# A change to a kernel

A Trainium2 kernel in raw Bass. Each change is traced through the code before it is run; then its result is given, and at the end why.

## The inputs

The reference program's inputs, by name, type and shape:

~~~text
x: float32 [64, 128, 128]
ctx_1024: float32 [64, 77, 128]
fside_BxSxS2_0: float32 [64, 128, 77]
mask_BxSxS2_ff0: float32 [64, 128, 77]
L0_attn_w_qkv: float32 [384, 128]
L0_attn_w_swiglu: float32 [256, 128]
L0_attn_w_out: float32 [128, 128]
L0_xattn_Wq: float32 [128, 128]
L0_xattn_bq: float32 [128]
L0_xattn_Wk: float32 [128, 128]
L0_xattn_bk: float32 [128]
L0_xattn_Wv: float32 [128, 128]
L0_xattn_bv: float32 [128]
L0_xattn_Wo: float32 [128, 128]
L0_xattn_bo: float32 [128]
L0_ffn_router_w: float32 [8, 128]
L0_ffn_expert_bias: float32 [8]
L0_ffn_w1: float32 [8, 256, 128]
L0_ffn_w3: float32 [8, 256, 128]
L0_ffn_w2: float32 [8, 128, 256]
L0_ffn_sw1: float32 [2, 256, 128]
L0_ffn_sw3: float32 [2, 256, 128]
L0_ffn_sw2: float32 [2, 128, 256]
L1_attn_W_in: float32 [128, 512]
L1_attn_b_in: float32 [512]
L1_attn_conv_w: float32 [256, 1, 4]
L1_attn_conv_b: float32 [256]
L1_attn_x_proj_w: float32 [256, 48]
L1_attn_dt_proj_w: float32 [16, 256]
L1_attn_dt_bias: float32 [256]
L1_attn_A_log: float32 [256, 16]
L1_attn_D_param: float32 [256]
L1_attn_W_out: float32 [256, 128]
L1_attn_b_out: float32 [128]
L1_xattn_Wq: float32 [128, 1024]
L1_xattn_bq: float32 [1024]
L1_xattn_Wk: float32 [128, 1024]
L1_xattn_bk: float32 [1024]
L1_xattn_Wv: float32 [128, 1024]
L1_xattn_bv: float32 [1024]
L1_xattn_Wo: float32 [1024, 128]
L1_xattn_bo: float32 [128]
L1_xattn_ln_gamma: float32 [128]
L1_xattn_ln_beta: float32 [128]
L1_ffn_w_gate: float32 [512, 128]
L1_ffn_w_up: float32 [512, 128]
L1_ffn_w_down: float32 [128, 512]
~~~

## The kernel

This version passes the check below. Parts that the changes do not touch are left out, as marked.

~~~python
from contextlib import ExitStack
import numpy as np
import concourse.bass as bass
from concourse import mybir
F32 = mybir.dt.float32
BF16 = mybir.dt.bfloat16
U32 = mybir.dt.uint32
ALU = mybir.AluOpType
ACT = mybir.ActivationFunctionType
AX = mybir.AxisListType
ds = bass.ds
B, T, D = 64, 128, 128
# ... lines 13 to 29 left out
        self.sem = sem
        self.per_pass = per_pass
    def at(self, done, k):
        return done * self.per_pass + k
def behind(i, n):
    return not isinstance(i, int) or i >= n
# ... lines 36 to 43 left out
        self.own, self.own_ctx = [], ExitStack()
# ... lines 45 to 49 left out
        self.own, self.own_ctx = [], ExitStack()
# ... lines 51 to 113 left out
def phase_aft(core):
    nc = core.nc
    x = core.x
    with ExitStack() as ctx:
# ... lines 118 to 142 left out
        v_ps = ps("a_v_ps", [128, GB, 128])
# ... lines 144 to 147 left out
        o_ps = v_ps
# ... lines 149 to 156 left out
        k_ready = sig("a_k_ready")
        q_ready = sig("a_q_ready")
        v_ready = sig("a_v_ready")
# ... lines 160 to 181 left out
        def on(g):
            return 0 <= g < NG
# ... lines 184 to 244 left out
        def _(act):
# ... lines 246 to 256 left out
            def copy_xnT(g):
                act.wait_ge(x_turned.sem, x_turned.at(g, 1))
                if g >= 2:
                    act.wait_ge(v_ready.sem, v_ready.at(g - 2, 1))
                nc.scalar.activation(xnT[:, g % 2, :], turn_ps[:, :], ACT.Copy).then_inc(xnT_ready.sem, 1)
            def square_k(g):
                act.wait_ge(k_ready.sem, k_ready.at(g, 1))
# ... lines 264 to 298 left out
            def copy_yT(g):
# ... lines 300 to 302 left out
                nc.scalar.activation(yT[:, :], turn_ps[:, :], ACT.Copy).then_inc(yT_ready.sem, 1)
# ... lines 304 to 328 left out
        def _(dve):
            def weigh(g):
                dve.wait_ge(w_ready.sem, w_ready.at(g, 1))
                dve.wait_ge(v_ready.sem, v_ready.at(g, 1))
                if g >= 1:
                    dve.wait_ge(kvsum_ready.sem, kvsum_ready.at(g - 1, 1))
                nc.vector.tensor_tensor(w_kv[:, 1, :, :], w_kv[:, 0, :, :], v_ps[:, :, :],
# ... lines 336 to 381 left out
        def _(pe):
# ... lines 383 to 397 left out
            def project_k(g):
# ... lines 399 to 401 left out
                project(g, k_ps, 1, k_ready)
# ... lines 403 to 406 left out
            def project_v(g):
# ... lines 408 to 411 left out
                project(g, v_ps, 2, v_ready)
# ... lines 413 to 471 left out
def phase_cross0(core):
    nc = core.nc
    x = core.x
    heads, dk, quads = 16, 8, 4
    per = heads // quads
    slots, v_slots = 5, 6
    with ExitStack() as ctx:
# ... lines 479 to 492 left out
        k_own = sb("b_k_own", [128, slots, per, S2])
        v_own = sb("b_v_own", [S2, v_slots, per * 128])
        p = sb("b_p", [128, slots, heads, S2])
        pT = sb("b_pT", [S2, per, quads, 128])
# ... lines 497 to 499 left out
        s_ps = ps("b_s_ps", [128, quads, 512])
        turn_ps = ps("b_turn_ps", [128, 2, 512])
        in_ps = ps("b_in_ps", [128, 512])
        c_ps = ps("b_c_ps", [128, 512])[:, 0:128]
        xT_ps, q_ps, k_ps = in_ps[:, 384:512], in_ps[:, 0:128], in_ps[:, 128:128 + S2]
        v_ps = in_ps[0:S2, 256:384]
        y_ps = s_ps[:, quads - 1, 384:512]
        scores = s_ps[:, :, 0:per * S2].rearrange("p r (j s) -> p r j s", s=S2)
        prepared = sig("b_prepared", 2)
# ... lines 509 to 516 left out
        k_ready = sig("b_k_ready")
        v_ready = sig("b_v_ready")
# ... lines 519 to 525 left out
        p_turned = sig("b_p_turned", per)
        pT_ready = sig("b_pT_ready", per)
        mixed = sig("b_mixed", per)
        cT_ready = sig("b_cT_ready")
        y_ready = sig("b_y_ready")
        x_steps = sig("b_x_steps", 2)
        def on(i, k):
            return not isinstance(i, int) or 0 <= i + k < B
        def around(eng, step):
            for i in range(-6, B + 1):
                step(i, i % slots)
        block = ctx.enter_context(nc.Block())
        @block.sync
        def _(sp):
            def load(i, s):
                if behind(i, 1):
                    sp.wait_ge(loaded.sem, loaded.at(i, 0))
                if behind(i, slots):
                    sp.wait_ge(projected.sem, projected.at(i - slots, 1))
                sp.dma_start(ctxT[:, s, :], core.ins["ctxT"][:, ds(i, 1), :].rearrange("p a s -> p (a s)")
                             ).then_inc(loaded.sem, 16)
                if behind(i, slots):
                    sp.wait_ge(side_ready.sem, side_ready.at(i - slots, 1))
                for n, name in enumerate(("fside", "mask")):
                    sp.dma_start(side[:, s, n, :], core.ins[name][ds(i, 1), :, :].rearrange("a t s -> (a t) s")
                                 ).then_inc(loaded.sem, 16)
            for i in range(B):
                load(i, i % slots)
            clear_spent(core, sp)
            sp.wait_ge(core.landed["m"].sem, core.landed["m"].value)
            sp.wait_ge(core.filled.sem, core.filled.value)
        @block.gpsimd
        def _(pool):
            def lower(i, s):
                pool.wait_ge(top_ready.sem, top_ready.at(i, 1))
                nc.gpsimd.tensor_tensor(p[:, s, :, :], p[:, s, :, :],
                                        top[:, s, :].unsqueeze(2).broadcast_to([128, heads, S2]),
                                        ALU.subtract).then_inc(lowered.sem, 1)
            def divide(i, s):
                pool.wait_ge(norm_steps.sem, norm_steps.at(i, 2))
                nc.gpsimd.tensor_tensor(p[:, s, :, :], p[:, s, :, :],
                                        norm[:, s, :].unsqueeze(2).broadcast_to([128, heads, S2]),
                                        ALU.mult).then_inc(p_normed.sem, 1)
            def add_side(i, s):
                pool.wait_ge(loaded.sem, loaded.at(i, 48))
                if behind(i, slots):
                    pool.wait_ge(biased.sem, biased.at(i - slots, 1))
                nc.gpsimd.tensor_tensor(side_sum[:, s, :], side[:, s, 0, :], side[:, s, 1, :],
                                        ALU.add).then_inc(side_ready.sem, 1)
            def add_bo(i, s):
                pool.wait_ge(x_normed.sem, x_normed.at(i, 1))
                nc.gpsimd.tensor_tensor(x[:, ds(i, 1), :].rearrange("p a d -> p (a d)"), xs[:, s, :],
                                        core.w["b_bo"][:, :], ALU.add).then_inc(bo_added.sem, 1)
            def step(i, s):
                if on(i, 3):
                    lower(i + 3, (s + 3) % slots)
                if on(i, 2):
                    divide(i + 2, (s + 2) % slots)
                if on(i, 5):
                    add_side(i + 5, s)
                    add_bo(i + 5, s)
            around(pool, step)
        @block.scalar
        def _(act):
            def normalise(i, s):
                if isinstance(i, int) and i == 0:
                    act.wait_ge(prepared.sem, prepared.at(0, 1))
                if behind(i, slots):
                    act.wait_ge(x_turned.sem, x_turned.at(i - slots, 1))
                    act.wait_ge(bo_added.sem, bo_added.at(i - slots, 1))
                nc.scalar.activation(xs[:, s, :], x[:, ds(i, 1), :].rearrange("p a d -> p (a d)"), ACT.Identity,
                                     bias=shift[:, ds(i, 1)],
                                     scale=core.rstd[:, ds(i, 1)]).then_inc(x_normed.sem, 1)
            def copy_xT(i, s):
                act.wait_ge(x_turned.sem, x_turned.at(i, 1))
                if behind(i, slots):
                    act.wait_ge(projected.sem, projected.at(i - slots, 1))
                nc.scalar.activation(xT[:, s, :], xT_ps, ACT.Copy).then_inc(xT_ready.sem, 1)
            def copy_q(i, s):
                act.wait_ge(projected.sem, projected.at(i, 1))
                if behind(i, slots):
# ... lines 607 to 612 stand in the diff
            def copy_p(i, s, j):
                act.wait_ge(p_turned.sem, p_turned.at(i, j + 1))
                if behind(i, 1):
                    act.wait_ge(mixed.sem, mixed.at(i - 1, j + 1))
                nc.scalar.activation(pT[:, j, :, :], turn_ps[0:S2, j % 2, :].rearrange("p (r t) -> p r t", t=128),
                                     ACT.Copy).then_inc(pT_ready.sem, 1)
            def copy_c(i, s):
                act.wait_ge(mixed.sem, mixed.at(i, per))
                if behind(i, slots):
                    act.wait_ge(y_ready.sem, y_ready.at(i - slots, 1))
                nc.scalar.activation(cT[:, s, :], c_ps, ACT.Identity,
                                     bias=core.w["b_bv"][:, 0:1]).then_inc(cT_ready.sem, 1)
            def step(i, s):
                if on(i, 6):
                    normalise(i + 6, (s + 1) % slots)
                if on(i, 5):
                    copy_xT(i + 5, s)
                for j in range(per):
                    if on(i, 0):
# ... lines 632 to 637 stand in the diff
                    copy_c(i, s)
            around(act, step)
            root_of_spread(core, act, "b")
        @block.vector
        def _(dve):
            nc.vector.scalar_tensor_tensor(shift[:, :], core.mean[:, :], -1.0, core.rstd[:, :],
                                           ALU.mult, ALU.mult).then_inc(prepared.sem, 1)
            nc.vector.memset(v_own[:, :, :], 0.0).then_inc(prepared.sem, 1)
            def keys(i, s):
                dve.wait_ge(q_ready.sem, q_ready.at(i, 1))
                if behind(i, slots):
                    dve.wait_ge(scored.sem, scored.at(i - slots, 1))
                nc.vector.scalar_tensor_tensor(
# ... lines 651 to 664 stand in the diff
                if behind(i, slots):
                    dve.wait_ge(p_turned.sem, p_turned.at(i - slots, per))
                nc.vector.tensor_tensor(
                    p[:, s, :, :].rearrange("p (r j) s -> p r j s", r=quads), scores,
                    side_sum[:, s, :].unsqueeze(1).unsqueeze(1).broadcast_to([128, quads, per, S2]),
                    ALU.add).then_inc(biased.sem, 1)
                dve.wait_ge(biased.sem, biased.at(i, 1))
                nc.vector.tensor_reduce(top[:, s, :], p[:, s, :, :], AX.X, ALU.max).then_inc(top_ready.sem, 1)
            def sums(i, s):
                dve.wait_ge(exped.sem, exped.at(i, 1))
                nc.vector.tensor_reduce(norm[:, s, :], p[:, s, :, :], AX.X, ALU.add).then_inc(norm_steps.sem, 1)
                dve.wait_ge(norm_steps.sem, norm_steps.at(i, 1))
                nc.vector.reciprocal(norm[:, s, :], norm[:, s, :]).then_inc(norm_steps.sem, 1)
            def leave(i, s):
                dve.wait_ge(y_ready.sem, y_ready.at(i, 1))
                dve.wait_ge(bo_added.sem, bo_added.at(i, 1))
                here = x[:, ds(i, 1), :].rearrange("p a d -> p (a d)")
                nc.vector.tensor_tensor(here, y_ps, here, ALU.add).then_inc(x_steps.sem, 1)
                dve.wait_ge(x_steps.sem, x_steps.at(i, 1))
                nc.vector.bn_stats(core.stats[:, ds(i, 1), :].rearrange("p a s -> p (a s)"),
                                   here).then_inc(x_steps.sem, 1)
            def step(i, s):
                if on(i, 3):
                    bias_max(i + 3, (s + 3) % slots)
                if on(i, -1):
                    leave(i - 1, (s - 1) % slots)
                if on(i, 2):
# ... lines 692 to 698 stand in the diff
        @block.tensor
        def _(pe):
            def turn_x(i, s):
# ... lines 702 to 707 stand in the diff
                pe.wait_ge(loaded.sem, loaded.at(i, 48))
                nc.tensor.matmul(q_ps, core.w["b_wq"][:, :], xT[:, s, :], start=True, stop=True)
                nc.tensor.matmul(k_ps, core.w["b_wk"][:, :], ctxT[:, s, :], start=True, stop=True)
                nc.tensor.matmul(v_ps, ctxT[:, s, :], core.w["b_wv"][:, :],
                                 start=True, stop=True).then_inc(projected.sem, 1)
            def score(i, s):
                pe.wait_ge(q_ready.sem, q_ready.at(i, 1))
                pe.wait_ge(k_ready.sem, k_ready.at(i, 1))
                if behind(i, 1):
                    pe.wait_ge(biased.sem, biased.at(i - 1, 1))
                if behind(i, 5):
                    pe.wait_ge(x_steps.sem, x_steps.at(i - 5, 1))
                for r in range(quads):
                    rows = slice(32 * r, 32 * r + 32)
                    last = nc.tensor.matmul(s_ps[:, r, 0:per * S2], qT[rows, s, :],
                                            k_own[rows, s, :, :].rearrange("p j s -> p (j s)"),
                                            start=True, stop=True)
                last.then_inc(scored.sem, 1)
            def turn_p(i, s, j):
                if j == 0:
                    pe.wait_ge(p_normed.sem, p_normed.at(i, 1))
                if j >= 2:
                    pe.wait_ge(pT_ready.sem, pT_ready.at(i, j - 1))
                elif behind(i, 1):
                    pe.wait_ge(pT_ready.sem, pT_ready.at(i - 1, j + 3))
                for r in range(quads):
                    last = nc.tensor.transpose(turn_ps[0:S2, j % 2, r * 128:(r + 1) * 128],
                                               p[:, s, per * r + j, :], core.ident[:, :])
                last.then_inc(p_turned.sem, 1)
            def mix(i, s, j):
                if j == 0:
                    pe.wait_ge(v_ready.sem, v_ready.at(i, 1))
                    if behind(i, 1):
                        pe.wait_ge(cT_ready.sem, cT_ready.at(i - 1, 1))
                pe.wait_ge(pT_ready.sem, pT_ready.at(i, j + 1))
                for r in range(quads):
                    cols = slice(32 * r, 32 * r + 32)
                    first = 32 * r + (128 - dk) * j
                    last = nc.tensor.matmul(c_ps[cols, :], v_own[:, i % v_slots, first:first + 32], pT[:, j, r, :],
                                            start=(j == 0), stop=(j == per - 1))
                last.then_inc(mixed.sem, 1)
            def project_out(i, s):
                pe.wait_ge(cT_ready.sem, cT_ready.at(i, 1))
                if on(i, 4):
                    pe.wait_ge(biased.sem, biased.at(i + 4, 1))
                else:
                    pe.wait_ge(x_steps.sem, x_steps.at(i - 1, 1))
                nc.tensor.matmul(y_ps, cT[:, s, :], core.w["b_wo"][:, :],
                                 start=True, stop=True).then_inc(y_ready.sem, 1)
            def step(i, s):
                if on(i, 5):
                    turn_x(i + 5, s)
                if on(i, 0):
                    turn_p(i, s, 0)
                    turn_p(i, s, 1)
                if on(i, 5):
                    project(i + 5, s)
                if on(i, -1):
                    project_out(i - 1, (s - 1) % slots)
                if on(i, 0):
                    mix(i, s, 0)
                    turn_p(i, s, 2)
                    mix(i, s, 1)
                    turn_p(i, s, 3)
                if on(i, 4):
                    score(i + 4, (s + 4) % slots)
                if on(i, 0):
                    mix(i, s, 2)
                    mix(i, s, 3)
            around(pe, step)
def phase_moe(core, block):
    nc = core.nc
    with ExitStack() as ctx:
        table = [ctx.enter_context(nc.sbuf_tensor(f"m_table{n}", [128, TILES], U32)) for n in range(2)]
        core.y_dram = nc.dram_tensor("m_y_scratch", [2 * B * T, D], F32, kind="Internal").ap()
        core.tabled = core.lasting("tabled", 1)
        core.rows_scattered = [core.lasting(f"m_scattered{n}", 128) for n in range(5)]
        core.y_scattered = [core.lasting(f"e_scattered{n}", 32) for n in range(8)]
        route_and_share(core, table, block)
        run_experts(core, table, core.y_dram, block)
def route_and_share(core, table, block):
# ... lines 789 to 791 left out
    slots = 5
    with ExitStack() as ctx:
# ... lines 794 to 859 left out
        core.shared_left = left
# ... lines 861 to 904 left out
        def _(act):
# ... lines 906 to 914 left out
            def double(g):
                act.wait_ge(x_normed.sem, x_normed.at(g, 1))
                nc.scalar.activation(xs[:, g % slots, 1, :, 0:D], xs[:, g % slots, 0, :, 0:D],
                                     ACT.Copy).then_inc(x_doubled.sem, 1)
            def copy_xT(g):
# ... lines 920 to 922 left out
                nc.scalar.activation(xT[:, g % 2, :], turn_ps[:, :], ACT.Copy).then_inc(xT_ready.sem, 1)
# ... lines 924 to 1148 left out
def run_experts(core, table, y_dram, block):
# ... lines 1150 to 1152 left out
    with ExitStack() as ctx:
# ... lines 1154 to 1182 left out
        prepared = sig("e_prepared", 3)
# ... lines 1184 to 1235 left out
        def _(act):
            def copy_xT(t):
# ... lines 1238 to 1240 left out
                nc.scalar.activation(xT[:, t % 2, :], turn_ps[:, t % 2, 0:ET], ACT.Copy).then_inc(xT_ready.sem, 1)
# ... lines 1242 to 1255 left out
        def _(dve):
# ... lines 1257 to 1288 left out
            last.then_inc(prepared.sem, 1)
            dve.wait_ge(prepared.sem, prepared.at(0, 1))
            nc.vector.tensor_tensor(core.conv_bias[:, :], core.tap_sum[:, :], core.w["s_b_in"][:, 0:halves], ALU.mult)
            nc.vector.tensor_tensor(core.early[:, :, :], core.early[:, :, :],
                                    core.w["s_b_in"][:, 0:halves].unsqueeze(2).broadcast_to(
                                        [128, halves, 3]), ALU.mult).then_inc(prepared.sem, 1)
            dve.wait_ge(prepared.sem, prepared.at(0, 2))
# ... lines 1296 to 1346 left out
def phase_scan(core, block):
# ... lines 1348 to 1364 left out
    with ExitStack() as ctx:
# ... lines 1366 to 1460 left out
        core.vp_dram = nc.dram_tensor("c_vp_scratch", [B * S2, 16 * 128], F32, kind="Internal").ap()
        lot_in = [sig(f"s_lot_in{n}", 16) for n in range(lot_slots)]
        core.lot_out = [sig(f"s_lot_out{n}", 16) for n in range(stages)]
# ... lines 1464 to 1679 left out
        def _(act):
# ... lines 1681 to 1696 left out
            def copy_xT(g, s):
# ... lines 1698 to 1702 left out
                nc.scalar.activation(xT[:, :, taps - 1:], f0_ps.rearrange("p (b t) -> p b t", t=T),
                                     ACT.Copy).then_inc(xT_ready.sem, 1)
# ... lines 1705 to 1728 left out
            def copy_proj(g, s):
# ... lines 1730 to 1733 left out
                nc.scalar.activation(bc_rows[:, :], f0_ps[rows_bc, :], ACT.Copy).then_inc(proj_copied.sem, 1)
                nc.scalar.activation(dtT[0:rank, :], f0_ps[rows_dt, :], ACT.Copy).then_inc(proj_copied.sem, 1)
# ... lines 1736 to 1800 left out
            def take_lot(unit):
# ... lines 1802 to 1806 left out
                nc.scalar.activation(stage[0:lot_width(j), unit % stages, :], f_ps[0:lot_width(j), bank_of(unit), :],
                                     ACT.Copy).then_inc(lot_taken.sem, 1)
# ... lines 1809 to 1815 left out
            def take_keys(k):
                act.wait_ge(keys_ready.sem, keys_ready.at(0, k + 1))
                act.wait_ge(bias_ready.sem, bias_ready.at(0, 1))
                for m in range(2):
                    last = nc.scalar.activation(quad_of(wqk, k, m), state[:, m, :], ACT.Copy)
                last.then_inc(keys_taken.sem, 1)
            def take_values(k):
                act.wait_ge(values_ready.sem, values_ready.at(0, k + 1))
                act.wait_ge(offset_ready.sem, offset_ready.at(0, 1))
                for m in range(2):
                    last = nc.scalar.activation(quad_of(wvo, k, m), y_ps[:, m, :], ACT.Copy)
                last.then_inc(values_taken.sem, 1)
            def take_bias():
                act.wait_ge(bias_ready.sem, bias_ready.at(0, 1))
                for m in range(2):
                    last = nc.scalar.activation(core.key_bias[:, fold_blocks * m:fold_blocks * (m + 1)],
                                                decay[:, m, 1, 0:fold_blocks], ACT.Copy)
# ... lines 1833 to 1838 left out
            nc.scalar.activation(core.w["c_bo"][:, :], f1_ps[:, 0:128], ACT.Copy).then_inc(offset_taken.sem, 1)
# ... lines 1840 to 2193 left out
def phase_cross1(core):
    nc = core.nc
    x = core.x
    heads, dk, banks = 16, 64, 4
    per = heads // banks
# ... lines 2199 to 2203 left out
    with ExitStack() as ctx:
# ... lines 2205 to 2237 left out
        scores = s_ps[:, :, 0:per * S2].rearrange("p r (j s) -> p r j s", s=S2)
# ... lines 2239 to 2266 left out
        def on(i):
            return 0 <= i < B
# ... lines 2269 to 2380 left out
        def _(act):
            def take_x(i):
# ... lines 2383 to 2385 left out
                nc.scalar.activation(xT[:, i % xT_slots, :], f_ps[:, x_no[i] % 2, 0:128],
                                     ACT.Copy, bias=1.0).then_inc(front_taken.sem, 1)
# ... lines 2388 to 2401 left out
            def exp(i):
                act.wait_ge(lowered.sem, lowered.at(i, 1))
                nc.scalar.activation(p[:, i % p_slots, :, :], p[:, i % p_slots, :, :], ACT.Exp,
                                     scale=dk ** -0.5).then_inc(exped.sem, 1)
            def copy_p(i, r):
# ... lines 2407 to 2409 left out
                if r < 2:
                    nc.scalar.activation(pT[:, i % 2, 4 * r:4 * r + 4, :],
                                         turn_ps[:, r, :].rearrange("p (c t) -> p c t", t=128),
                                         ACT.Copy).then_inc(pT_ready.sem, 1)
                else:
                    nc.scalar.activation(pT[:, i % 2, lumps - 2, :], turn_ps[:, 0, 0:128], ACT.Copy)
                    nc.scalar.activation(pT[0:last_lump, i % 2, lumps - 1, :], turn_ps[0:last_lump, 0, 128:256],
                                         ACT.Copy).then_inc(pT_ready.sem, 1)
# ... lines 2418 to 2432 left out
        def _(dve):
# ... lines 2434 to 2453 left out
            def lower(i):
# ... lines 2455 to 2457 left out
                nc.vector.tensor_tensor(
                    p[:, i % p_slots, :, :].rearrange("p (r j) s -> p r j s", r=banks), scores,
                    top[:, :].rearrange("p (r j) -> p r j", r=banks).unsqueeze(3).broadcast_to(
                        [128, banks, per, S2]), ALU.subtract).then_inc(lowered.sem, 1)
# ... lines 2462 to 2544 left out
        def _(pe):
# ... lines 2546 to 2566 left out
            def score(i):
# ... lines 2568 to 2573 left out
                for r in range(banks):
                    last = nc.tensor.matmul(scores[:, r, :, :], xT[:, i % xT_slots, :],
                                            k[:, g % 2, per * r:per * (r + 1), S2 * e:S2 * (e + 1)],
# ... lines 2577 to 2619 left out
def phase_quantised(core):
# ... lines 2621 to 2626 left out
    with ExitStack() as ctx:
# ... lines 2628 to 2684 left out
        def on(k, d, count=pairs):
            return 0 <= k + d < count
# ... lines 2687 to 2731 left out
        def _(act):
# ... lines 2733 to 2748 left out
            def copy_x(g):
# ... lines 2750 to 2752 left out
                nc.scalar.activation(xqT[:, g % 2, :, :].rearrange("p b t -> p (b t)"), xT_ps,
                                     ACT.Copy).then_inc(xT_ready.sem, 1)
# ... lines 2755 to 2766 left out
            def copy_h(k, e):
# ... lines 2768 to 2770 left out
                nc.scalar.activation(hqT[:, e, :], hT_ps[e], ACT.Copy).then_inc(hT_ready.sem, 1)
# ... lines 2772 to 2932 left out
        core = Core(nc, ctx, ins, out)
        core.x = core.sb("x", [128, B, 128])
        core.stats = core.sb("stats", [128, B, 6])
        core.mean = core.sb("mean", [128, B])
        core.rstd = core.sb("rstd", [128, B])
        core.stat_gap = core.sb("stat_gap", [128, B])
        core.stat_root = core.sb("stat_root", [128, B])
        core.stat_turn = core.sb("stat_turn", [128, B])
        core.minus_half = core.sb("minus_half", [128, B])
        core.euler = core.sb("euler", [128, 32])
        core.ln_eps = core.sb("ln_eps", [128, 1])
        core.neg_rate = core.sb("neg_rate", [128, 2, 16])
        core.rms_eps = core.sb("rms_eps", [128, 2 * GB])
        core.key_bias = core.sb("key_bias", [128, 16])
        core.decay_rate = core.sb("s_decay_rate", [128, 2, 16])
        core.tap_sum = core.sb("s_tap_sum", [128, 2])
        core.conv_bias = core.sb("s_conv_bias", [128, 2])
        core.early = core.sb("s_early", [128, 2, 3])
        core.skip_w = core.sb("s_skip_w", [128, 2, 128])
        core.folded = ctx.enter_context(nc.semaphore("folded"))
        core.rooted = ctx.enter_context(nc.semaphore("rooted"))
        core.rows_dram = nc.dram_tensor("m_rows_scratch", [FILLS * 128 * FILL_ROWS, ROW], F32, kind="Internal").ap()
        core.filled = Landed(ctx.enter_context(nc.semaphore("filled")), FILLS)
        core.x_early = [Landed(ctx.enter_context(nc.semaphore(f"x_early{g}")), 1) for g in range(EARLY)]
        core.w = {}
        core.landed = {phase: Landed(ctx.enter_context(nc.semaphore(f"weights_{phase}")), len(names))
                       for phase, names in WEIGHTS.items()}
# ... lines 2960 to 2967 left out
        core.fill = layer0.enter_context(nc.sbuf_tensor("fill", [128, FILL_ROWS, ROW], F32))
        core.ident, core.upper = core.w["ident"], core.w["upper"]
# ... lines 2970 to 2977 left out
        core.ident16 = core.sb("q_ident16", [128, 128], BF16)
        core.ternary = core.sb("q_ternary", [128, 3, 512], BF16)
        core.w_mean = core.sb("q_w_mean", [128, 3])
        core.whole = core.sb("q_whole", [128, 1])
# ... lines 2982 to 2987 left out
        self.sem = sem
# ... lines 2989 to 3080 left out
~~~

## The check

Each version is built for the chip and then run in the instruction-level simulator with its race detector on. The run must end, and the outputs must be finite and agree with the reference within bounds. A version can fail by a data race, a semaphore race, a deadlock, NaN or inf, wrong values, a read of memory that it has not written, or a refusal by the build. The simulator fills memory that was never written with NaN and refuses most reads of bytes that still belong to an earlier tile.

## Change 1, to the kernel above

~~~diff
--- before.py
+++ after.py
@@ -607,6 +607,14 @@
                     act.wait_ge(scored.sem, scored.at(i - slots, 1))
                 nc.scalar.activation(qT[:, s, :], q_ps, ACT.Identity,
                                      bias=core.w["b_bq"][:, 0:1]).then_inc(q_ready.sem, 1)
+            def values(i, s):
+                if i == 0:
+                    act.wait_ge(prepared.sem, prepared.at(0, 2))
+                if behind(i, v_slots):
+                    act.wait_ge(mixed.sem, mixed.at(i - v_slots, per))
+                own = v_own[:, i % v_slots, :].rearrange("p (j r c) -> p j r c", j=per, r=quads)[:, :, :, 0:dk]
+                nc.scalar.activation(own, v_ps.rearrange("p (r j c) -> p j r c", r=quads, j=per),
+                                     ACT.Copy).then_inc(v_ready.sem, 1)
             def exp(i, s):
                 act.wait_ge(lowered.sem, lowered.at(i, 1))
                 nc.scalar.activation(p[:, s, :, :], p[:, s, :, :], ACT.Exp).then_inc(exped.sem, 1)
@@ -632,6 +640,8 @@
                         copy_p(i, s, j)
                     if j == 1 and on(i, 5):
                         copy_q(i + 5, s)
+                if on(i, 5):
+                    values(i + 5, s)
                 if on(i, 3):
                     exp(i + 3, (s + 3) % slots)
                 if on(i, 0):
@@ -651,14 +661,6 @@
                     k_own[:, s, :, :], k_ps.unsqueeze(1).broadcast_to([128, per, S2]),
                     core.w["b_bk"][:, :], core.w["head_mask"][:, :].unsqueeze(2).broadcast_to([128, per, S2]),
                     ALU.add, ALU.mult).then_inc(k_ready.sem, 1)
-            def values(i, s):
-                if i == 0:
-                    dve.wait_ge(prepared.sem, prepared.at(0, 2))
-                if behind(i, v_slots):
-                    dve.wait_ge(mixed.sem, mixed.at(i - v_slots, per))
-                own = v_own[:, i % v_slots, :].rearrange("p (j r c) -> p j r c", j=per, r=quads)[:, :, :, 0:dk]
-                nc.vector.tensor_copy(own, v_ps.rearrange("p (r j c) -> p j r c", r=quads, j=per)
-                                      ).then_inc(v_ready.sem, 1)
             def bias_max(i, s):
                 dve.wait_ge(scored.sem, scored.at(i, 1))
                 dve.wait_ge(side_ready.sem, side_ready.at(i, 1))
@@ -692,7 +694,6 @@
                     sums(i + 2, (s + 2) % slots)
                 if on(i, 5):
                     keys(i + 5, s)
-                    values(i + 5, s)
             around(dve, step)
             dve.wait_ge(x_steps.sem, x_steps.at(B - 1, 2))
             finish_statistics(core, dve, "b")
@@ -702,6 +703,7 @@
                 pe.wait_ge(x_normed.sem, x_normed.at(i, 1))
                 if behind(i, 1):
                     pe.wait_ge(v_ready.sem, v_ready.at(i - 1, 1))
+                    pe.wait_ge(k_ready.sem, k_ready.at(i - 1, 1))
                 nc.tensor.transpose(xT_ps, xs[:, s, :], core.ident[:, :]).then_inc(x_turned.sem, 1)
             def project(i, s):
                 pe.wait_ge(xT_ready.sem, xT_ready.at(i, 1))
~~~

### Trace

1. Hunks in order.
   - ACT gains `values(i, s)`. It reads `v_ps` (part of `in_ps`), writes `v_own[:, i % v_slots, :]`, waits on `prepared` and `mixed`, and increments `v_ready`.
   - ACT `step` calls `values(i + 5, s)` after the `j` loop and before `exp`.
   - DVE loses its `values` definition, with the `prepared` and `mixed` waits.
   - DVE `step` loses the call after `keys(i + 5, s)`.
   - PE `turn_x` gains `pe.wait_ge(k_ready.sem, k_ready.at(i - 1, 1))`.

2. Legality of the new ACT instruction. The input is `in_ps[0:S2, 256:384]`, rearranged to partition plus `j r c` = 4, 4, 8. The output is `v_own` with the same shape: 512 columns split as j=4, r=4, c=32, of which 0:8 are kept. ACT may read PSUM and write SBUF. Partitions start at 0 on both sides. `ACT` and `quads`, `per`, `dk` are in scope. No tile is added. This closes.

3. Does `v_own` get its zeros before the first write? DVE runs `shift` (prepared 1), then `memset(v_own)` (prepared 2). ACT `values(0)` waits `prepared.at(0, 2)`; both increments come from one in-order queue, and 2 needs both. ACT's own queue order carries that wait forward to later trips. Slot reuse: `values(6)` waits `mixed.at(0, 4)`, the last matmuls of `mix(0, 3)`, which read slot 0. Closed by `act.wait_ge(mixed.sem, mixed.at(i - v_slots, per))`.

4. Could ACT block in a cycle? Middle trip, step i=10: ACT does `copy_p(10, 0..3)`, `copy_q(15)`, then `values(15)`, which waits `mixed.at(9, 4)`. PE finished `mix(9, 3)` at its step 9, and ACT's preceding `copy_p(10, 0)` already waits `mixed.at(9, 1)`. PE needs `v_ready(15)` only at step 11 in `turn_x(16)` and at step 15 in `mix(15, 0)`. The new `k_ready(15)` wait sits at the same `turn_x(16)`; DVE issues `keys(15)` at its step 10, and formerly `values(15)` followed it on that queue, so `v_ready(15)` already demanded as much progress. Last trip: `on(i, 5)` ends at i=58 with item 63, and no `turn_x(64)` exists. No cycle appears.

5. Is `in_ps` safely overwritten? `turn_x(i)` writes columns 384:512 of that bank. It now waits both `v_ready(i-1)` from ACT and `k_ready(i-1)` from DVE. `keys` waits `q_ready`, so the `q_ps` read is also behind it. `project(i)` comes after on PE. PE against each reader is closed by the added line.

6. Which banks do the two readers use? `in_ps = ps("b_in_ps", [128, 512])` is 512 fp32 values, or 2048 bytes: one bank. `k_ps` is columns 128:128+S2 on 128 partitions, and `v_ps` is columns 256:384 on partitions 0:S2. Both touch quadrant 0 of the same bank. The Trainium skill's PSUM page states that ScalarE and VectorE accessing one bank × quadrant together raise a collision, reads against reads included, even at disjoint columns.

7. Is `keys(i)` on DVE ordered with `values(i)` on ACT? First trip, i=-5, item 0. PE finishes `project(0)`. ACT runs `copy_xT(0)`; no `copy_p` runs because `on(-5, 0)` is false. At j=1 `copy_q(0)` runs and increments `q_ready` to 1. ACT next runs `values(0)`, waiting only `prepared.at(0, 2)`, set at the start of the block. DVE `keys(0)` waits `q_ready.at(0, 1)`, the same increment. Both reads become eligible at that point. ACT never waits on `k_ready`, and `keys` never waits on `v_ready`.

8. Could a later step supply the order indirectly? For item 15, ACT between `copy_q(15)` and `values(15)` waits `p_turned(10, 3)` and `p_turned(10, 4)`. PE before `turn_p(10, 3)` has waited `k_ready(14)` through `turn_x(15)`, not `k_ready(15)`; `score(14)` also asks only for 14. Nothing orders the pair in steady state either. In the old code `keys` then `values` shared the DVE queue, and `copy_q` was ordered before `keys` by `q_ready`, so ACT's `copy_q` and the DVE reads of this bank for the same item never overlapped. The removal broke that property.

9. Ranking. The unordered ACT and DVE reads of the `in_ps` bank begin at item 0, right after `q_ready`, and recur for all 64 items. Data values, slots and semaphore counts otherwise hold. The forecast is a PSUM bank conflict between `values(0)` on ACT and `keys(0)` on DVE, reported as a race.

Verdict before the run: it fails with a data race (chance of passing: 6 in 100).

### Result

The version failed with a data race.

~~~text
PsumBankConflict: PSUM bank conflict (core 0): DVE READ(b_in_ps) and the earlier Activation READ(b_in_ps) both use PSUM bank 6, partitions 0-31, and nothing orders them: the earlier instruction is Activation instruction #393 and engine DVE is only synchronized with Activation instructions through #392.
Prior Instruction I-3250 : ACT Activation wait:S[b_prepared]>=2 out=[dt.float32@b_v_own_set:[[3072, 77], [32, 16], [1, 8]]] in=[dt.float32@b_in_ps_set+256:[[512, 77], [8, 4], [32, 4], [1, 8]], 0, 1, 0] func=ActivationFunctionType.Copy  update:S[b_v_ready]++1
Current Instruction I-5008 : DVE TensorScalarPtr wait:S[b_q_ready]>=1 out=[dt.float32@b_k_own_set:[[1540, 128], [1, 308]]] in=[dt.float32@b_in_ps_set+128:[[512, 128], [0, 4], [1, 77]], dt.float32@w_b_bk_set:[[1, 128], [1, 1]], dt.float32@w_head_mask_set:[[4, 128], [1, 4], [0, 77]]] op0=AluOpType.add reverse0=False op1=AluOpType.mult reverse1=False apply_transpose=False is_tensor_scalar_addr=False is_scalar_tensor_tensor=True is_tensor_tensor_scan=False negate_second_output=False  update:S[b_k_ready]++1
~~~

## Trying a fix

Step 7 found this fault: Activation instruction #393, I-3250, is `values(0)`; I-5008 is `keys(0)`, both on bank 6, partitions 0-31. `values` must wait for the `k_ready` of its own item. Waiting there keeps the old order; `keys` already waits for `copy_q`.

~~~diff
--- before.py
+++ after.py
@@ -613,4 +613,5 @@
                 if behind(i, v_slots):
                     act.wait_ge(mixed.sem, mixed.at(i - v_slots, per))
+                act.wait_ge(k_ready.sem, k_ready.at(i, 1))
                 own = v_own[:, i % v_slots, :].rearrange("p (j r c) -> p j r c", j=per, r=quads)[:, :, :, 0:dk]
                 nc.scalar.activation(own, v_ps.rearrange("p (r j c) -> p j r c", r=quads, j=per),
~~~

Each `values(i)` now follows `keys(i)`, and `turn_x(i + 1)` keeps the next use of the bank behind both. The new risk is a cycle: at step i, `keys(i + 5)` needs `copy_q(i + 5)`, which ACT issues earlier, while `bias_max`, `leave` and `sums` ask for nothing ACT issues after `values(i + 5)`. No space or count changes. What remains is a fault in left-out lines, which seems unlikely. Chance of passing: 93 in 100.

The patched version passed the check.

The run confirms that the added wait removes the conflict and causes no deadlock; the patched version was not run on a chip. The patch cures the fault and gives up the overlap of the two reads. ACT's queue is in order, so what follows `values(i + 5)` in a step, `exp(i + 3)` and `copy_c(i)`, is now also held behind `keys(i + 5)`. The `k_ready` wait in `turn_x` is now redundant, since `v_ready` follows `k_ready`. Making `keys` wait for `v_ready` of its item would be another place to mend, not run here; that line in `turn_x` would then be needed.

## Why change 1 failed

The deciding rule is in the Trainium skill's PSUM page and in the message: two engines may not use one bank × quadrant unordered, reads against reads included. By that page a chip that overlaps them raises `PSUM_COLLISION`, and colliding readers mostly get wrong data (not run here). Before the change, DVE's queue order protected these reads.

The trace in hindsight. Steps 6 and 7 decided it, and both hold. The first result settles step 7 for item 0. Step 8's claim for later items was not shown by that run, which reported item 0, though the printed waits support it.

Step 4's freedom from deadlock was not settled by the failing run; the patched version ran to the end with one more wait on ACT. Step 6 took fp32 from the `ps` helper, whose definition is left out; the message's `dt.float32@b_in_ps_set` with a row of 512 confirms it.

To carry over. When a PSUM read moves from one engine to another, list every access to that bank and quadrant by another engine, reads and writes alike, and find the chain of waits and queue order that orders it against the moved read, because order that came from a shared queue goes with the move.
